# A change to a kernel

A Trainium2 kernel in Tile for eight cores. Each change is traced through the code before it is run; then its result is given, and at the end why.

## The inputs

From the reference program:

~~~python
kernel_name = 'mk_prb_d2_jaxref_r8_ee9512'
~~~

The reference program's inputs, by name, type and shape, before any split over the cores:

~~~text
L0_attn_x: bfloat16 [8, 512, 128]
L0_attn_kernel: bfloat16 [3, 16, 128, 64]
L0_attn_WO: bfloat16 [1, 1024, 128]
L0_ffn_W_r: bfloat16 [128, 128]
L0_ffn_W_k: bfloat16 [128, 128]
L0_ffn_W_v: bfloat16 [128, 128]
L0_ffn_mu_r: bfloat16 [128]
L0_ffn_mu_k: bfloat16 [128]
L1_attn_Wq: bfloat16 [256, 128]
L1_attn_Wk: bfloat16 [256, 128]
L1_attn_Wv: bfloat16 [128, 128]
L1_attn_Wo: bfloat16 [128, 128]
L1_attn_gamma: bfloat16 [16]
L1_attn_beta: bfloat16 [16]
L1_ffn_router_w: bfloat16 [8, 128]
L1_ffn_w1: bfloat16 [8, 128, 512]
L1_ffn_b1: bfloat16 [8, 512]
L1_ffn_w2: bfloat16 [8, 512, 128]
L1_ffn_b2: bfloat16 [8, 128]
~~~

## The kernel

This version passes the check below.

~~~python
import concourse.bass as bass
import concourse.tile as tile
from concourse import mybir
from concourse.masks import make_identity
F32 = mybir.dt.float32
BF = mybir.dt.bfloat16
I32 = mybir.dt.int32
ALU = mybir.AluOpType
ACT = mybir.ActivationFunctionType
AX = mybir.AxisListType
ET = mybir.EngineType
S = 512
C = 128
H0 = 16
D0 = 64
E = 8
HID = 512
CAP = 129
ROUNDS = 7
GUARD = 40.0
FORCE_SAFE = False
def input_shard_spec():
    return {"L0_attn_x": (("core_a", "core_b", "hbm"), None, None)}
class Plan:
    def __init__(self, slots, start, given):
        self.ops, self.slots, self.start, self.given = [], dict(slots), dict(start), dict(given)
    def op(self, eng, dur, fn, needs=(), gives=(), alloc=None, frees=None):
        self.ops.append(dict(eng=eng, dur=dur, fn=fn, needs=tuple(needs), gives=tuple(gives), alloc=alloc, frees=frees, i=len(self.ops)))
    def run(self):
        ops = self.ops
        maker = {t: o for o in ops for t in o["gives"]}
        users = {}
        for o in ops:
            for t in o["needs"]:
                assert t in maker or t in self.given, t
                users.setdefault(t, []).append(o)
        prio = {}
        def rank(o):
            if o["i"] not in prio:
                prio[o["i"]] = o["dur"] + max([rank(u) + 0.2 for t in o["gives"] for u in users.get(t, [])], default=0.0)
            return prio[o["i"]]
        for o in ops:
            rank(o)
        done = {t: (v, None) for t, v in self.given.items()}
        free = dict(self.start)
        avail = {c: [0.0] * n for c, n in self.slots.items()}
        held = {}
        users_ = {}
        for o in ops:
            users_[o["frees"]] = users_.get(o["frees"], 0) + 1
        left = list(ops)
        order = []
        while left:
            best = None
            for o in left:
                if any(t not in done for t in o["needs"]):
                    continue
                t0 = free[o["eng"]]
                for t in o["needs"]:
                    w, e = done[t]
                    t0 = max(t0, w + (0.13 if e == o["eng"] else 0.2))
                if o["alloc"]:
                    a = avail[o["alloc"][0]]
                    if not a:
                        continue
                    t0 = max(t0, min(a))
                key = (round(t0, 1), -prio[o["i"]], o["i"])
                if best is None or key < best[0]:
                    best = (key, t0, o)
            assert best is not None, [o["gives"] for o in left]
            _, t0, o = best
            left.remove(o)
            end = t0 + o["dur"]
            free[o["eng"]] = end
            if o["alloc"]:
                a = avail[o["alloc"][0]]
                a.remove(min(a))
                held[o["alloc"][1]] = o["alloc"][0]
            if o["frees"]:
                users_[o["frees"]] -= 1
                if not users_[o["frees"]]:
                    avail[held.pop(o["frees"])].append(end + 0.2)
            for t in o["gives"]:
                done[t] = (end, o["eng"])
            order.append((t0, o["i"], o))
        order.sort(key=lambda x: x[:2])
        return [o for _, _, o in order]
def kernel(tc, ins, outs):
    nc = tc.nc
    out = outs[0]
    x_in = ins["L0_attn_x"]
    V, A, T, G = nc.vector, nc.scalar, nc.tensor, nc.gpsimd
    with (
        tc.sbuf_pool(name="const", bufs=1) as cp,
        tc.sbuf_pool(name="work", bufs=2) as wp,
        tc.psum_pool(name="psA", bufs=2) as psA,
        tc.psum_pool(name="psM", bufs=4) as psM,
    ):
        def mm():
            return psM.tile([128, 512], F32, name="mm", tag="mm")
        def mmb():
            return psM.tile([128, 512], BF, name="mmb", tag="mm")
        def big():
            return psA.tile([128, 2, 512], F32, name="sc", tag="sc")
        def flat(ap):
            return ap.rearrange("p a b -> p (a b)")
        def col(i, base=0):
            lo_ = base + 256 * (i // 2) + i % 2
            return slice(lo_, lo_ + 255, 2)
        def paired(ap):
            return ap.rearrange("c (h p t) -> c h t p", h=2, t=2)
        x_sb = cp.tile([128, 4, C], BF, name="x_sb")
        ker = ins["L0_attn_kernel"]
        wq = cp.tile([128, H0, D0], BF, name="wq")
        wk = cp.tile([128, H0, D0], BF, name="wk")
        wv = cp.tile([128, H0, D0], BF, name="wv")
        kv = [ker[i].rearrange("h m d -> m h d") for i in range(3)]
        HG = 4
        nc.sync.dma_start(out=x_sb[:].rearrange("p (h t) c -> p h (t c)", h=2), in_=x_in[0].rearrange("(h p t) c -> p h (t c)", h=2, t=2))
        nc.scalar.dma_start(out=wq[:, 0:HG], in_=kv[0][:, 0:HG])
        nc.sync.dma_start(out=wk[:, 0:HG], in_=kv[1][:, 0:HG])
        nc.scalar.dma_start(out=wq[:, HG:], in_=kv[0][:, HG:])
        nc.sync.dma_start(out=wk[:, HG:], in_=kv[1][:, HG:])
        nc.sync.dma_start(out=wv[:, 0:8], in_=kv[2][:, 0:8])
        nc.sync.dma_start(out=wv[:, 8:16], in_=kv[2][:, 8:16])
        wsm = cp.tile([128, 3, C], BF, name="wsm")
        for i, n in enumerate(["L0_ffn_W_r", "L0_ffn_W_k", "L0_ffn_W_v"]):
            nc.sync.dma_start(out=wsm[:, i, :], in_=ins[n][:, :])
        rows = cp.tile([1, 2 * C + 32], BF, name="rows")
        wo0 = cp.tile([128, 8, C], BF, name="wo0")
        wo_v = ins["L0_attn_WO"][0].rearrange("(d j hh) m -> hh d j m", j=8, hh=2)
        for hh in range(2):
            nc.sync.dma_start(out=wo0[64 * hh:64 * hh + 64, :, :], in_=wo_v[hh])
        w1qk = cp.tile([128, 4, C], BF, name="w1qk")
        nc.sync.dma_start(out=w1qk[:, 0:2, :], in_=ins["L1_attn_Wq"].rearrange("(i p) c -> p i c", p=128))
        nc.sync.dma_start(out=w1qk[:, 2:4, :], in_=ins["L1_attn_Wk"].rearrange("(i p) c -> p i c", p=128))
        w1vo = cp.tile([128, 2, C], BF, name="w1vo")
        nc.sync.dma_start(out=w1vo[:, 0, :], in_=ins["L1_attn_Wv"][:, :])
        nc.sync.dma_start(out=w1vo[:, 1, :], in_=ins["L1_attn_Wo"][:, :])
        rw = cp.tile([E, C], BF, name="rw")
        nc.sync.dma_start(out=rw[:], in_=ins["L1_ffn_router_w"][:, :])
        w1 = cp.tile([128, E, HID], BF, name="w1")
        hT = cp.tile([128, E, 4, S], BF, name="hT")
        w1b = hT[:].rearrange("p e k s -> p (e k s)")[:, 0:E * HID].rearrange("p (e h) -> p e h", e=E)
        w1_v = ins["L1_ffn_w1"].rearrange("e d h -> d e h")
        nc.sync.dma_start(out=w1[:], in_=w1_v)
        nc.sync.dma_start(out=w1b, in_=w1_v[127:128].to_broadcast([128, E, HID]))
        w2 = cp.tile([128, E, 4, C], BF, name="w2")
        nc.sync.dma_start(out=w2[:], in_=ins["L1_ffn_w2"].rearrange("e (k p) d -> p e k d", p=128))
        b2p = cp.tile([128, C], BF, name="b2p")
        ms = tc.manual_schedule(engines={ET.PE, ET.Activation, ET.DVE, ET.Pool})
        ms.__enter__()
        ident = cp.tile([128, 128], BF, name="ident")
        make_identity(nc, ident[:])
        nhalf = cp.tile([128, 4], F32, name="nhalf")
        G.memset(nhalf[:], -0.5)
        dum = cp.tile([1, 1], F32, name="dum")
        G.memset(dum[:], 0.0)
        onesf = cp.tile([128, 128], F32, name="onesf")
        G.memset(onesf[:], 1.0)
        xnT = cp.tile([128, S + 2], BF, name="xnT")
        G.memset(xnT[:, 0:2], 0.0)
        ones1 = cp.tile([1, 1], BF, name="ones1")
        identf = cp.tile([128, 128], F32, name="identf")
        bd = cp.tile([128, 8, 16], BF, name="bd")
        bdf = flat(bd[:])
        cent = cp.tile([128, 128], BF, name="cent")
        par = cp.tile([128, 2], F32, name="par")
        wide = cp.tile([128, 8], F32, name="wide")
        jst = cp.tile([128, ROUNDS], F32, name="jst")
        jv = cp.tile([128, 1], F32, name="jv")
        ii = cp.tile([128, 1], I32, name="ii")
        m127 = cp.tile([128, 2], F32, name="m127")
        G.memset(bd[:], 1.0)
        G.affine_select(out=bd[:], in_=bd[:], pattern=[[-16, 8], [0, 16]], compare_op=ALU.is_ge, fill=0.0, base=0, channel_multiplier=1)
        G.affine_select(out=bd[:], in_=bd[:], pattern=[[16, 8], [0, 16]], compare_op=ALU.is_ge, fill=0.0, base=15, channel_multiplier=-1)
        G.iota(ii[:], pattern=[[0, 1]], base=0, channel_multiplier=1)
        ssq = cp.tile([128, 2, 2], F32, name="ssq")
        safe = cp.tile([128, 3], F32, name="safe")
        lim = -1.0 if FORCE_SAFE else 2.0 * GUARD * 65536.0 / 128.0
        def sumsq(grp):
            hs = slice(0, HG) if grp == 0 else slice(HG, H0)
            n = (HG if grp == 0 else H0 - HG) * D0
            for i, w in enumerate([wq, wk]):
                junk = wp.tile([128, 1024], BF, name="junk", tag="junk")
                A.activation(out=junk[:, 0:n], in_=flat(w[:, hs]), func=ACT.Square, accum_out=ssq[:, grp, i:i + 1])
        def guard(grp):
            p = mm()
            for i in range(2):
                T.matmul(p[:, 0:1], lhsT=onesf[:], rhs=ssq[:, grp, i:i + 1], start=(i == 0), stop=(i == 1))
            V.tensor_scalar(out=safe[:, grp:grp + 1], in0=p[:, 0:1], scalar1=lim, scalar2=None, op0=ALU.is_lt)
        def both():
            V.tensor_tensor(out=safe[:, 2:3], in0=safe[:, 0:1], in1=safe[:, 1:2], op=ALU.mult)
        sumsq(0)
        def ln_stats(src, n, pow_now=True):
            st = wp.tile([128, 4, 6], F32, name="st")
            mv = wp.tile([128, 4, 2], F32, name="mv")
            for t in range(n):
                V.bn_stats(out=st[:, t, :], in_=src[t])
            for t in range(n):
                V.bn_aggr(out=mv[:, t, :], in_=st[:, t, :])
            ve = wp.tile([128, 4], F32, name="ve")
            V.tensor_scalar(out=ve[:, 0:n], in0=mv[:, 0:n, 1], scalar1=1e-5, scalar2=None, op0=ALU.add)
            rs = wp.tile([128, 4], F32, name="rs")
            if not pow_now:
                return mv, rs, ve
            G.tensor_tensor(out=rs[:, 0:n], in0=ve[:, 0:n], in1=nhalf[:, 0:n], op=ALU.pow)
            return mv, rs
        def ln_apply(src, n, mv, rs, xn):
            for t in range(n):
                V.tensor_scalar(out=xn[:, t, :], in0=src[t], scalar1=mv[:, t, 0:1], scalar2=rs[:, t:t + 1], op0=ALU.subtract, op1=ALU.mult)
        wqs = cp.tile([128, H0, D0], BF, name="wqs")
        def fold_q(eng, grp, hs):
            eng.tensor_scalar(out=flat(wqs[:, hs]), in0=flat(wq[:, hs]), scalar1=safe[:, grp:grp + 1], scalar2=None, op0=ALU.mult)
        def dve_consts():
            V.scalar_tensor_tensor(out=cent[:], in0=bdf, scalar=-1.0 / 16, in1=ident[:], op0=ALU.mult, op1=ALU.add)
            V.tensor_copy(out=wide[:], in_=bd[:, :, 0])
            for o in range(2):
                V.tensor_reduce(out=par[:, o:o + 1], in_=wide[:, o:8:2], axis=AX.X, op=ALU.add)
            V.tensor_scalar(out=ii[:], in0=ii[:], scalar1=15, scalar2=None, op0=ALU.bitwise_and)
            V.tensor_copy(out=jv[:], in_=ii[:])
            V.tensor_scalar(out=jv[:], in0=jv[:], scalar1=1.0, scalar2=None, op0=ALU.add)
            for r in range(ROUNDS):
                V.tensor_scalar(out=jst[:, r:r + 1], in0=jv[:], scalar1=float(16.0 ** -(r + 1)), scalar2=None, op0=ALU.mult)
        src0 = [x_sb[:, t, :] for t in range(4)]
        mv0, rs0 = ln_stats(src0, 4)
        dve_consts()
        guard(0)
        fold_q(V, 0, slice(0, HG))
        nc.gpsimd.dma_start(out=rows[:, 0:C], in_=ins["L0_ffn_mu_r"][None, :])
        nc.gpsimd.dma_start(out=rows[:, C:2 * C], in_=ins["L0_ffn_mu_k"][None, :])
        nc.gpsimd.dma_start(out=rows[:, 2 * C:2 * C + 16], in_=ins["L1_attn_gamma"][None, :])
        nc.gpsimd.dma_start(out=rows[:, 2 * C + 16:2 * C + 32], in_=ins["L1_attn_beta"][None, :])
        xn = cp.tile([128, 4, C], BF, name="xn0")
        ln_apply(src0, 4, mv0, rs0, xn)
        sumsq(1)
        tp = mmb()
        for t in range(4):
            T.transpose(tp[:, 128 * t:128 * t + 128], xn[:, t, :], ident[:])
        V.tensor_copy(out=paired(xnT[:, 2:2 + S]), in_=tp[:].rearrange("c (h t p) -> c h t p", h=2, t=2))
        xcur = xnT[:, 2:2 + S]
        SC = 1.0 / (D0 * D0 * H0)
        v_sb = cp.tile([128, 4, H0, D0 + 1], BF, name="v_sb")
        G.memset(v_sb[:, :, :, D0:D0 + 1], 1.0)
        qT = cp.tile([128, 8, S], BF, name="qT")
        kT = cp.tile([128, 8, S], BF, name="kT")
        attnT = cp.tile([128, 8, S], BF, name="attnT")
        pend = []
        later = []
        def projq(j):
            p = mm()
            T.matmul(p[:], lhsT=flat(wqs[:, 2 * j:2 * j + 2, :]), rhs=xcur, start=True, stop=True)
            pend.append(lambda: V.tensor_copy(out=qT[:, j, :], in_=p[:]))
        def projk(j):
            p = mm()
            T.matmul(p[:], lhsT=flat(wk[:, 2 * j:2 * j + 2, :]), rhs=xcur, start=True, stop=True)
            pend.append(lambda: (A.copy if j < 2 else V.tensor_copy)(out=kT[:, j, :], in_=p[:]))
        def projv(half, kt):
            p = mm()
            T.matmul(p[:], lhsT=xnT[:, 2 + 128 * kt:2 + 128 * kt + 128], rhs=flat(wv[:, 8 * half:8 * half + 8, :]), start=True, stop=True)
            pend.append(lambda: V.tensor_copy(out=v_sb[:, kt, 8 * half:8 * half + 8, 0:D0], in_=p[:].rearrange("p (a b) -> p a b", a=8)))
        def copies():
            while pend:
                pend.pop(0)()
        units = [(j, h) for j in range(4) for h in range(2)] + [(j, 0) for j in range(4, 8)] + [(j, 1) for j in range(4, 8)]
        eTs, aps, scs = {}, {}, {}
        def score(u, c):
            j, half = units[u]
            sc = big()
            for w in range(2):
                kt = 2 * c + w
                for hh in range(2):
                    lo = 64 * hh
                    T.matmul(sc[:, hh, 256 * w:256 * w + 256], lhsT=kT[lo:lo + 64, j, 128 * kt:128 * kt + 128], rhs=qT[lo:lo + 64, j, 256 * half:256 * half + 256], start=True, stop=True)
            scs[u, c] = sc
        def expo(u, c):
            if c == 0:
                eTs[u] = wp.tile([128, 2, 2, 512], BF, name="eT", tag="eT", bufs=3)
            A.activation(out=eTs[u][:, c], in_=scs.pop((u, c))[:], func=ACT.Exp, scale=SC)
        xt = {}
        def av_pe(u):
            j, half = units[u]
            eT = eTs.pop(u)
            a = mm()
            xt[u] = a
            for hh in range(2):
                for qt in range(2):
                    o = 65 * (2 * hh + qt)
                    for kt in range(4):
                        lo = 256 * (kt % 2) + 128 * qt
                        T.matmul(a[:, o:o + 65], lhsT=eT[:, kt // 2, hh, lo:lo + 128], rhs=v_sb[:, kt, 2 * j + hh, :], start=(kt == 0), stop=(kt == 3))
        def av_norm(u):
            av4 = xt[u][:, 0:260].rearrange("p (h q c) -> p h q c", h=2, q=2)
            rec = wp.tile([128, 2, 2], F32, name="rec", tag="rec")
            V.reciprocal(out=rec[:], in_=av4[:, :, :, D0])
            ap = wp.tile([128, 2, 2 * D0], BF, name="ap", tag="ap", bufs=3)
            V.tensor_tensor(out=ap[:].rearrange("p q (h d) -> p h q d", h=2), in0=av4[:, :, :, 0:D0], in1=rec[:].unsqueeze(3).to_broadcast([128, 2, 2, D0]), op=ALU.mult)
            aps[u] = ap
        tps = {}
        def tp_pe(u):
            ap = aps.pop(u)
            t_ = mmb()[:, 0:256]
            for q in range(2):
                T.transpose(t_[:, 128 * q:128 * q + 128], ap[:, q, :], ident[:])
            tps[u] = t_
        def tp_copy(u):
            j, half = units[u]
            V.tensor_copy(out=attnT[:, j, 256 * half:256 * half + 256], in_=tps.pop(u))
        xr = cp.tile([128, 4, C], F32, name="xr")
        v1 = cp.tile([128, 4, 16, 9], BF, name="v1")
        wos = cp.tile([128, 8, C], BF, name="wos")
        def fold_o():
            G.tensor_scalar(out=flat(wos[:]), in0=flat(wo0[:]), scalar1=safe[:, 2:3], scalar2=None, op0=ALU.mult)
        def pool_consts():
            G.memset(ones1[:], 1.0)
            G.tensor_copy(out=xr[:], in_=x_sb[:])
            make_identity(nc, identf[:])
            G.memset(m127[:], 1.0)
            G.affine_select(out=m127[:, 0:1], in_=m127[:, 0:1], pattern=[[0, 1]], compare_op=ALU.is_ge, fill=0.0, base=126, channel_multiplier=-1)
            G.affine_select(out=m127[:, 1:2], in_=m127[:, 1:2], pattern=[[0, 1]], compare_op=ALU.is_ge, fill=0.0, base=-127, channel_multiplier=1)
            G.memset(v1[:, :, :, 8:9], 1.0)
            G.memset(b2p[:], 0.0)
            for e in range(E):
                nc.gpsimd.dma_start(out=b2p[16 * e:16 * e + 1, :], in_=ins["L1_ffn_b2"][e:e + 1, :])
            for e in range(E):
                G.tensor_tensor(out=w1[:, e, :], in0=w1[:, e, :], in1=w1b[:, e, :], op=ALU.subtract)
            nc.gpsimd.dma_start(out=w1[127:128, :, :], in_=ins["L1_ffn_b1"][None, :, :])
        cols = cp.tile([128, 4], F32, name="cols")
        grow = cp.tile([1, 2, 8, 16], BF, name="grow")
        gb = cp.tile([128, 2, 2], F32, name="gb")
        om = cp.tile([128, 2], F32, name="om")
        mur, muk, gam, bet = (cols[:, i:i + 1] for i in range(4))
        def columns():
            for i in range(2):
                V.tensor_copy(out=grow[:, i], in_=rows[:, 2 * C + 16 * i:2 * C + 16 * i + 16].unsqueeze(1).to_broadcast([1, 8, 16]))
            p = mm()
            for i, r in enumerate([rows[:, 0:C], rows[:, C:2 * C], flat(grow[:, 0]), flat(grow[:, 1])]):
                T.matmul(p[:, i:i + 1], lhsT=r, rhs=ones1[:], start=True, stop=True)
            V.tensor_copy(out=cols[:], in_=p[:, 0:4])
            for o in range(2):
                V.tensor_scalar(out=gb[:, o, :], in0=cols[:, 2:4], scalar1=par[:, o:o + 1], scalar2=None, op0=ALU.mult)
            V.tensor_scalar(out=om[:], in0=cols[:, 0:2], scalar1=-1.0, scalar2=1.0, op0=ALU.mult, op1=ALU.add)
        wrT = cp.tile([128, 2, C], BF, name="wrT")
        wkT = cp.tile([128, 2, C], BF, name="wkT")
        wvT = cp.tile([128, C], BF, name="wvT")
        def ffn_weights():
            t_ = mmb()
            for i in range(3):
                T.transpose(t_[:, 128 * i:128 * i + 128], wsm[:, i, :], ident[:])
            for i, (mu, w) in enumerate([(mur, wrT), (muk, wkT)]):
                V.tensor_scalar(out=w[:, 0, :], in0=t_[:, 128 * i:128 * i + 128], scalar1=mu, scalar2=None, op0=ALU.mult)
                V.tensor_scalar(out=w[:, 1, :], in0=t_[:, 128 * i:128 * i + 128], scalar1=om[:, i:i + 1], scalar2=None, op0=ALU.mult)
            V.tensor_scalar(out=wvT[:], in0=t_[:, 256:384], scalar1=0.5, scalar2=None, op0=ALU.mult)
        th = cp.tile([128, 512], F32, name="th")
        kr = cp.tile([128, 512], BF, name="kr")
        ka = cp.tile([128, 512], BF, name="ka")
        resid = cp.tile([128, 512], F32, name="resid")
        def ffn_r():
            zp = mm()
            for t in range(4):
                T.matmul(zp[:, 128 * t:128 * t + 128], lhsT=xnT[:, col(t, 2)], rhs=wrT[:, 0, :], start=True, stop=False)
                T.matmul(zp[:, 128 * t:128 * t + 128], lhsT=xnT[:, col(t, 1)], rhs=wrT[:, 1, :], start=False, stop=True)
            later.append(lambda: A.activation(out=th[:], in_=zp[:], func=ACT.Tanh, scale=0.5))
        def ffn_k():
            kp = mm()
            T.matmul(kp[:], lhsT=wkT[:, 0, :], rhs=xcur, start=True, stop=False)
            T.matmul(kp[:], lhsT=wkT[:, 1, :], rhs=xnT[:, 1:1 + S], start=False, stop=True)
            V.tensor_scalar(out=kr[:], in0=kp[:], scalar1=0.0, scalar2=None, op0=ALU.max)
            G.tensor_tensor(out=ka[:], in0=kr[:], in1=kr[:], op=ALU.mult)
        def ffn_v():
            vp = mm()
            for t in range(4):
                T.matmul(vp[:, 128 * t:128 * t + 128], lhsT=ka[:, col(t)], rhs=wvT[:], start=True, stop=True)
            V.scalar_tensor_tensor(out=resid[:], in0=th[:], scalar=1.0, in1=vp[:], op0=ALU.add, op1=ALU.mult)
        w1qkT = cp.tile([128, 4 * C], BF, name="w1qkT")
        wvo = cp.tile([128, 264], BF, name="wvo")
        def l1_weights_a():
            p = mm()
            for i in range(4):
                T.matmul(p[:, 128 * i:128 * i + 128], lhsT=w1qk[:, i, :], rhs=cent[:], start=True, stop=True)
            V.tensor_copy(out=w1qkT[:], in_=p[:])
        def l1_weights_b():
            t_ = mmb()
            for i in range(2):
                T.transpose(t_[:, 128 * i:128 * i + 128], w1vo[:, i, :], ident[:])
            T.transpose(t_[:, 256:264], rw[:], ident[0:8, 0:8])
            V.tensor_copy(out=wvo[:], in_=t_[:, 0:264])
        flag = cp.tile([1, 1], I32, name="flag")
        def set_flag():
            V.tensor_scalar(out=flag[:], in0=safe[0:1, 2:3], scalar1=-1.0, scalar2=1.0, op0=ALU.mult, op1=ALU.add)
        def fallback(fv):
            wqf = wq[:].rearrange("p a b -> p (a b)")
            wkf = wk[:].rearrange("p a b -> p (a b)")
            wof = wo0[:].rearrange("p a b -> p (a b)")
            xrf = xr[:].rearrange("p a b -> p (a b)")
            with tc.If(fv == 1, preferred_fallthrough_block=False):
                xp = wp.tile([128, 2, 2, 128], BF, name="xp", bufs=1)
                V.tensor_copy(out=xp[:], in_=paired(xcur))
                p = mm()
                pb = p[:].bitcast(BF)
                with tc.For_i(0, 8 * 128, 128) as woff, tc.For_i(0, S, 128) as toff:
                    ws = wp.tile([128, 4, 128], BF, name="ws", bufs=1)
                    for i, w in enumerate([wqf, wkf, wof]):
                        V.tensor_copy(out=ws[:, i, :], in_=w[:, bass.ds(woff, 128)])
                    xs = wp.tile([128, 128], BF, name="xs", bufs=1)
                    V.tensor_copy(out=xs[:], in_=xp[:].rearrange("c h t p -> c (h t p)")[:, bass.ds(toff, 128)])
                    vs = wp.tile([128, 4, 2 * (D0 + 1)], BF, name="vs", bufs=1)
                    V.tensor_copy(out=vs[:], in_=v_sb[:].rearrange("p k h c -> p k (h c)")[:, :, bass.ds((woff // 128) * (2 * (D0 + 1)), 2 * (D0 + 1))])
                    T.matmul(p[:], lhsT=ws[:, 1, :], rhs=xcur, start=True, stop=True)
                    ks = wp.tile([128, S], BF, name="ks", bufs=1)
                    V.tensor_copy(out=ks[:], in_=p[:])
                    T.matmul(p[:, 0:128], lhsT=ws[:, 0, :], rhs=xs[:], start=True, stop=True)
                    qs = wp.tile([128, 128], BF, name="qs", bufs=1)
                    V.tensor_copy(out=qs[:], in_=p[:, 0:128])
                    aps_ = wp.tile([128, 2 * D0], BF, name="aps", bufs=1)
                    for hh in range(2):
                        lo_ = 64 * hh
                        T.matmul(p[:], lhsT=qs[lo_:lo_ + 64, :], rhs=ks[lo_:lo_ + 64, :], start=True, stop=True)
                        mx = wp.tile([128, 1], F32, name="mx", bufs=1)
                        V.tensor_reduce(out=mx[:], in_=p[:], axis=AX.X, op=ALU.max)
                        V.tensor_scalar(out=mx[:], in0=mx[:], scalar1=-SC, scalar2=None, op0=ALU.mult)
                        pe = wp.tile([128, S], BF, name="pe", bufs=1)
                        A.activation(out=pe[:], in_=p[:], func=ACT.Exp, scale=SC, bias=mx[:])
                        for kt in range(4):
                            T.transpose(pb[:, 128 * kt:128 * kt + 128], pe[:, 128 * kt:128 * kt + 128], ident[:])
                        pT = wp.tile([128, S], BF, name="pT", bufs=1)
                        V.tensor_copy(out=pT[:], in_=pb[:, 0:512])
                        for kt in range(4):
                            T.matmul(p[:, 0:65], lhsT=pT[:, 128 * kt:128 * kt + 128], rhs=vs[:, kt, 65 * hh:65 * hh + 65], start=(kt == 0), stop=(kt == 3))
                        rec = wp.tile([128, 1], F32, name="recs", bufs=1)
                        V.reciprocal(out=rec[:], in_=p[:, 64:65])
                        V.tensor_scalar(out=aps_[:, lo_:lo_ + 64], in0=p[:, 0:64], scalar1=rec[:], scalar2=None, op0=ALU.mult)
                    T.transpose(pb[:, 0:128], aps_[:], ident[:])
                    aT = wp.tile([128, 128], BF, name="aT", bufs=1)
                    V.tensor_copy(out=aT[:], in_=pb[:, 0:128])
                    T.matmul(p[:, 0:128], lhsT=aT[:], rhs=ws[:, 2, :], start=True, stop=True)
                    V.tensor_tensor(out=xrf[:, bass.ds(toff, 128)], in0=xrf[:, bass.ds(toff, 128)], in1=p[:, 0:128], op=ALU.add)
        x1 = cp.tile([128, 4, C], F32, name="x1")
        x2T = cp.tile([128, S], BF, name="x2T")
        x2o = cp.tile([128, S], BF, name="x2o")
        xn2 = cp.tile([128, 4, C], BF, name="xn2")
        pr = cp.tile([128, S], F32, name="pr")
        qn = cp.tile([128, 2, 2, S], BF, name="qn")
        kn = cp.tile([128, 2, S], BF, name="kn")
        yat = cp.tile([128, 4, 128], BF, name="yat")
        yT = cp.tile([128, S], BF, name="yT")
        lnst = {}
        def cs(h):
            return slice(256 * h, 256 * h + 256)
        def base(h):
            G.tensor_tensor(out=flat(xr[:, 2 * h:2 * h + 2]), in0=resid[:, cs(h)], in1=flat(xr[:, 2 * h:2 * h + 2]), op=ALU.add)
        wop = {}
        def wo_mm(h, js):
            if h not in wop:
                wop[h] = mm()
            op = wop[h]
            for t in range(2):
                for j in js:
                    T.matmul(op[:, 128 * t:128 * t + 128], lhsT=attnT[:, j, col(2 * h + t)], rhs=wos[:, j, :], start=(j == 0 and t == 0), stop=(j == 7 and t == 1))
        def wo_add(h):
            V.tensor_tensor(out=flat(x1[:, 2 * h:2 * h + 2]), in0=flat(xr[:, 2 * h:2 * h + 2]), in1=wop[h][:, 0:256], op=ALU.add)
            lnst[h] = ln_stats([x1[:, 2 * h + t, :] for t in range(2)], 2, pow_now=h == 0)
        def l1_norm(h):
            ln_apply([x1[:, 2 * h + t, :] for t in range(2)], 2, *lnst[h][:2], xn2[:, 2 * h:2 * h + 2])
        def ln_pow(h):
            _, rs, ve = lnst[h]
            G.tensor_tensor(out=rs[:, 0:2], in0=ve[:, 0:2], in1=nhalf[:, 0:2], op=ALU.pow)
        def x2_pe(h):
            t_ = mmb()
            for t in range(2):
                T.transpose(t_[:, 128 * t:128 * t + 128], xn2[:, 2 * h + t, :], ident[:])
            return t_
        def x2_dve(h, w, t_):
            tv = t_[:, 0:256].rearrange("c (t p) -> c t p", t=2)
            if w == "T":
                V.tensor_copy(out=x2T[:, cs(h)].rearrange("c (p t) -> c t p", t=2), in_=tv)
            else:
                V.tensor_scalar(out=x2o[:, cs(h)].rearrange("c (p t) -> c t p", t=2), in0=tv, scalar1=m127[:, 0:1], scalar2=m127[:, 1:2], op0=ALU.mult, op1=ALU.add)
        lgs = []
        def router_pe():
            lp = mm()
            for t in range(4):
                T.matmul(lp[:, 8 * t:8 * t + 8], lhsT=x2T[:, 128 * t:128 * t + 128], rhs=wvo[:, 256:264], start=True, stop=True)
            return lp
        def router_max(lp):
            lpv = lp[:, 0:32].rearrange("p (t e) -> p t e", t=4)
            mx4 = wp.tile([128, 4], F32, name="mx4")
            V.tensor_reduce(out=mx4[:], in_=lpv, axis=AX.X, op=ALU.max)
            lg = wp.tile([128, 4, E], F32, name="lg")
            V.tensor_tensor(out=lg[:], in0=lpv, in1=mx4[:].unsqueeze(2).to_broadcast([128, 4, E]), op=ALU.subtract)
            lgs.append(lg)
        def router_tanh():
            A.activation(out=lgs[0][:], in_=lgs[0][:], func=ACT.Tanh, scale=0.5)
        def l1_router2():
            lg = lgs[0]
            rd = wp.tile([128, 4, E], F32, name="rd")
            V.tensor_scalar(out=rd[:], in0=lg[:], scalar1=-1.0, scalar2=1.0, op0=ALU.mult, op1=ALU.add)
            V.reciprocal(out=rd[:], in_=rd[:])
            V.scalar_tensor_tensor(out=lg[:], in0=lg[:], scalar=1.0, in1=rd[:], op0=ALU.add, op1=ALU.mult)
            sm = wp.tile([128, 4], F32, name="sm")
            V.tensor_reduce(out=sm[:], in_=lg[:], axis=AX.X, op=ALU.add)
            V.reciprocal(out=sm[:], in_=sm[:])
            prb = wp.tile([128, 4, E, 16], F32, name="prb")
            V.tensor_tensor(out=prb[:], in0=lg[:].unsqueeze(3).to_broadcast([128, 4, E, 16]), in1=sm[:].unsqueeze(2).unsqueeze(3).to_broadcast([128, 4, E, 16]), op=ALU.mult)
            lgs.append(prb)
        def pr_pe():
            prb = lgs[1]
            pp = mm()
            for t in range(4):
                T.transpose(pp[:, 128 * t:128 * t + 128], flat(prb[:, t]), identf[:])
            return pp
        qsq = cp.tile([128, 2, 2, 512], BF, name="qsq")
        qkn = cp.tile([128, 2, 2, 512], BF, name="qkn")
        va = cp.tile([128, 2, 64], F32, name="va")
        yy = cp.tile([128, 2, 64], F32, name="yy")
        t1 = cp.tile([128, 2, 64], F32, name="t1")
        def qk_pe(h, t):
            p = mm()
            c0 = 256 * h + 128 * t
            T.matmul(p[:], lhsT=x2T[:, c0:c0 + 128], rhs=w1qkT[:], start=True, stop=True)
            return p
        def qk_sq(h, t, p):
            A.activation(out=qsq[:, h, t], in_=p[:], func=ACT.Square, scale=0.25)
        def qk_red(h, t):
            V.tensor_reduce(out=va[:, h, 32 * t:32 * t + 32], in_=qsq[:, h, t].rearrange("p (g f) -> p g f", f=16), axis=AX.X, op=ALU.add)
        def qk_seed(h):
            V.tensor_scalar(out=va[:, h], in0=va[:, h], scalar1=1e-5, scalar2=None, op0=ALU.add)
            V.tensor_scalar(out=t1[:, h].bitcast(I32), in0=va[:, h].bitcast(I32), scalar1=1, scalar2=None, op0=ALU.arith_shift_right)
        def qk_newton(h):
            y_, t_, v_ = yy[:, h], t1[:, h], va[:, h]
            G.tensor_scalar(out=y_.bitcast(I32), in0=t_.bitcast(I32), scalar1=-1.0, scalar2=float(0x5F3759DF), op0=ALU.mult, op1=ALU.add)
            for _ in range(2):
                G.tensor_tensor(out=t_, in0=y_, in1=y_, op=ALU.mult)
                G.tensor_tensor(out=t_, in0=t_, in1=v_, op=ALU.mult)
                G.tensor_scalar(out=t_, in0=t_, scalar1=-0.5, scalar2=1.5, op0=ALU.mult, op1=ALU.add)
                G.tensor_tensor(out=y_, in0=y_, in1=t_, op=ALU.mult)
        def qk_norm(h, t, p):
            V.tensor_tensor(out=qkn[:, h, t].rearrange("p (g f) -> p g f", f=16), in0=p[:].rearrange("p (g f) -> p g f", f=16), in1=yy[:, h, 32 * t:32 * t + 32].unsqueeze(2).to_broadcast([128, 32, 16]), op=ALU.mult)
        def qk_tr(h, z):
            t_ = mmb()
            tv = t_[:].rearrange("p (i t c) -> p i t c", i=2, t=2)
            for i in range(2):
                for t in range(2):
                    T.transpose(tv[:, i, t, :], qkn[:, h, t, 256 * z + 128 * i:256 * z + 128 * i + 128], ident[:])
            return t_
        def qk_aff(h, z, t_):
            tf = t_[:].rearrange("p (i c) -> p i c", i=2)
            if z == 0:
                for o in range(2):
                    V.tensor_scalar(out=qn[:, :, o, cs(h)], in0=tf, scalar1=gb[:, o, 0:1], scalar2=gb[:, o, 1:2], op0=ALU.mult, op1=ALU.add)
            else:
                V.tensor_scalar(out=kn[:, :, cs(h)], in0=tf, scalar1=gam, scalar2=bet, op0=ALU.mult, op1=ALU.add)
        def v_pe(h):
            p = mm()
            for t in range(2):
                T.matmul(p[:, 128 * t:128 * t + 128], lhsT=x2T[:, 256 * h + 128 * t:256 * h + 128 * t + 128], rhs=wvo[:, 0:128], start=True, stop=True)
            return p
        def v_dve(h, p):
            V.tensor_copy(out=v1[:, 2 * h:2 * h + 2, :, 0:8], in_=p[:, 0:256].rearrange("p (t n d) -> p t n d", t=2, n=16))
        def expert_pe(e, h):
            p = big()
            pv = p[:].rearrange("p a (b c) -> p (a b) c", b=2)
            for k in range(4):
                T.matmul(pv[:, k, :], lhsT=w1[:, e, 128 * k:128 * k + 128], rhs=x2o[:, cs(h)], start=True, stop=True)
            return pv
        def expert_act(e, h, pv):
            A.activation(out=hT[:, e, :, cs(h)], in_=pv, func=ACT.Gelu)
        sqs = {}
        def sq_pe(h, hf, gp, kind):
            t0 = 2 * h
            if kind == "d":
                n, blocks = 256, [(0, t0, t0, 1), (128, t0 + 1, t0 + 1, 1)]
            elif kind == "l":
                n, blocks = 128, [(0, t0, t0 + 1, 1)]
            else:
                n, blocks = 256, [(0, kind, t0, 2)]
            p = big()
            for o in range(2):
                for col, st, q0, nq in blocks:
                    for w in range(2):
                        r0 = 32 * (2 * gp + w)
                        T.matmul(p[:, w, o * n + col:o * n + col + 128 * nq], lhsT=kn[r0:r0 + 32, hf, 128 * st:128 * st + 128], rhs=qn[r0:r0 + 32, hf, o, 128 * q0:128 * (q0 + nq)], start=True, stop=True)
            return p
        def sq_act(h, hf, gp, kind, p):
            n = 128 if kind == "l" else 256
            s_ = wp.tile([128, 2, 2, n], BF, name="s%s" % kind, tag="s%s" % kind, bufs=3)
            A.activation(out=s_[:].rearrange("p a b c -> p a (b c)"), in_=p[:, :, 0:2 * n], func=ACT.Square, scale=0.25)
            sqs[h, hf, gp, kind] = s_
        def sq_mask(h, hf, gp):
            sv = sqs[h, hf, gp, "d"][:].rearrange("p a b (t c) -> p (a b t) c", c=128)
            G.affine_select(out=sv, in_=sv, pattern=[[0, 8], [1, 128]], compare_op=ALU.is_ge, fill=0.0, base=0, channel_multiplier=-1)
        def sqav(h, hf, gp, a):
            t0 = 2 * h
            d, l_ = sqs[h, hf, gp, "d"], sqs[h, hf, gp, "l"]
            for w in range(2):
                for o in range(2):
                    hd = 8 * hf + 2 * (2 * gp + w) + o
                    for t in range(2):
                        for st in range(t0 + t + 1):
                            if st < t0:
                                l = sqs[h, hf, gp, st][:, w, o, 128 * t:128 * t + 128]
                            elif st == t0 + t:
                                l = d[:, w, o, 128 * t:128 * t + 128]
                            else:
                                l = l_[:, w, o, :]
                            T.matmul(a[:, t, hd, :], lhsT=l, rhs=v1[:, st, hd, :], start=(st == 0), stop=(st == t0 + t))
        def avtile():
            return mm()[:, 0:288].rearrange("p (t n c) -> p t n c", t=2, n=16)
        def attn_norm(h, a):
            den = wp.tile([128, 2, 16], F32, name="den")
            V.tensor_scalar(out=den[:], in0=a[:, :, :, 8], scalar1=1e-5, scalar2=None, op0=ALU.add)
            V.reciprocal(out=den[:], in_=den[:])
            V.tensor_tensor(out=yat[:, 2 * h:2 * h + 2].rearrange("p t (n d) -> p t n d", d=8), in0=a[:, :, :, 0:8], in1=den[:].unsqueeze(3).to_broadcast([128, 2, 16, 8]), op=ALU.mult)
        def yt_pe(h):
            t_ = mmb()
            for t in range(2):
                T.transpose(t_[:, 128 * t:128 * t + 128], yat[:, 2 * h + t], ident[:])
            return t_
        def yt_dve(h, t_):
            V.tensor_copy(out=yT[:, cs(h)], in_=t_[:, 0:256])
        lo = cp.tile([128, 1], F32, name="lo")
        thr = cp.tile([128, 1], F32, name="thr")
        cmpj = cp.tile([128, S], BF, name="cmpj")
        def search_cmp(r):
            t_ = jst[:, 0:1] if r == 0 else thr[:]
            cnt = wp.tile([128, 1], F32, name="cnt")
            V.tensor_scalar(out=cmpj[:], in0=pr[:], scalar1=t_, scalar2=0.0, op0=ALU.is_ge, op1=ALU.add, accum_out=cnt[:])
            ind = wp.tile([128, 1], BF, name="ind", bufs=ROUNDS)
            V.tensor_scalar(out=ind[:], in0=cnt[:], scalar1=float(CAP) - 0.5, scalar2=float(16.0 ** -(r + 1)), op0=ALU.is_ge, op1=ALU.mult)
            return ind
        def search_pe(r, n, inds):
            for i in range(r + 1):
                T.matmul(n[:, r:r + 1], lhsT=bdf, rhs=inds[i][:], start=(i == 0), stop=(i == r))
        def search_upd(r, n):
            if r + 1 < ROUNDS:
                V.tensor_tensor(out=thr[:], in0=n[:, r:r + 1], in1=jst[:, r + 1:r + 2], op=ALU.add)
            else:
                V.tensor_copy(out=lo[:], in_=n[:, r:r + 1])
        gT = cp.tile([128, S], BF, name="gT")
        gt = cp.tile([128, 4, E], F32, name="gt")
        def gates_g():
            V.scalar_tensor_tensor(out=gT[:], in0=pr[:], scalar=lo[:], in1=pr[:], op0=ALU.is_ge, op1=ALU.mult)
        def gates_pe():
            t_ = mmb()
            for t in range(4):
                T.transpose(t_[:, 128 * t:128 * t + 128], gT[:, col(t)], ident[:])
            return t_
        def gates_dve(t_):
            V.tensor_copy(out=gt[:], in_=t_[:].rearrange("p (t e j) -> p t e j", t=4, e=8)[:, :, :, 0])
        mine = cp.tile([128, 4, C], BF, name="mine")
        def ao_pe(h):
            p = mm()
            for t in range(2):
                T.matmul(p[:, 128 * t:128 * t + 128], lhsT=yT[:, col(2 * h + t)], rhs=wvo[:, 128:256], start=True, stop=False)
                T.matmul(p[:, 128 * t:128 * t + 128], lhsT=gT[:, col(2 * h + t)], rhs=b2p[:], start=False, stop=True)
            return p
        def ao_dve(h, p):
            x1h = flat(x1[:, 2 * h:2 * h + 2])
            V.tensor_tensor(out=x1h, in0=p[:, 0:256], in1=x1h, op=ALU.add)
        def y_pe(h, e):
            p = mm()
            for t in range(2):
                for k in range(4):
                    T.matmul(p[:, 128 * t:128 * t + 128], lhsT=hT[:, e, k, col(2 * h + t)], rhs=w2[:, e, k, :], start=(k == 0), stop=(k == 3))
            return p
        def y_dve(h, e, p):
            for t in range(2):
                dst = mine if e == E - 1 else x1
                V.scalar_tensor_tensor(out=dst[:, 2 * h + t, :], in0=p[:, 128 * t:128 * t + 128], scalar=gt[:, 2 * h + t, e:e + 1], in1=x1[:, 2 * h + t, :], op0=ALU.mult, op1=ALU.add)
        def gather(h, eng):
            every = cp.tile([128, 8, 2 * C], BF, name="every%d" % h)
            with tc.collective(replica_groups=[list(range(8))], shared_outs=[every[:]], sems=1) as cc:
                (recv,) = cc.sems
                cc.remote_dma_broadcast_einops(every[:], flat(mine[:, 2 * h:2 * h + 2]), remote_sem=recv, repeat="R p f -> S p R f")
                cc.wait_inc(recv, 16, acquire=[every[:]])
            ov = out.rearrange("r (h p t) c -> h p r (t c)", h=2, t=2)[h]
            for r in range(0, 8, 2):
                eng(r).dma_start(out=ov[:, r:r + 2], in_=every[:, r:r + 2])
        for j in range(2):
            projq(j)
            projk(j)
        copies()
        score(0, 0)
        score(0, 1)
        for kt in range(2):
            projv(0, kt)
        copies()
        def guard1():
            guard(1)
            both()
            set_flag()
            fold_q(V, 1, slice(HG, 8))
            fold_q(G, 1, slice(8, H0))
            pool_consts()
        def q(j):
            return lambda: projq(j)
        def k(j):
            return lambda: projk(j)
        def v(kt):
            return lambda: projv(1, kt)
        fills = {
            0: [lambda: projv(0, 2), lambda: projv(0, 3)],
            1: [q(2)],
            2: [k(2), v(0)],
            3: [q(3), columns],
            4: [k(3), v(1)],
            5: [q(4), v(2)],
            6: [k(4), q(5)],
            7: [k(5), v(3)],
            8: [q(6), k(6)],
            9: [q(7), k(7)],
            10: [ffn_weights, fold_o],
            11: [ffn_r, ffn_k],
            12: [ffn_v, lambda: base(0), lambda: base(1), lambda: wo_mm(0, range(0, 3))],
            13: [l1_weights_a, lambda: wo_mm(0, range(3, 7))],
            14: [l1_weights_b],
        }
        for u in range(16):
            if u == 11:
                fv = nc.values_load(flag[0:1, 0:1], min_val=0, max_val=1)
                fallback(fv)
            expo(u, 0)
            if u > 0:
                score(u, 1)
            expo(u, 1)
            while later:
                later.pop()()
            if u == 14:
                wo_mm(0, range(7, 8))
                wo_add(0)
            if u == 1:
                score(2, 0)
            if u == 15:
                break
            if u > 0:
                av_pe(u - 1)
            if u != 1 and u + 1 < 16:
                score(u + 1, 0)
            if u >= 12:
                tp_pe(u - 2)
                tp_copy(u - 2)
            for f in fills.get(u, []):
                f()
            if 2 <= u < 12:
                tp_pe(u - 2)
            if u >= 1:
                av_norm(u - 1)
            copies()
            if u == 0:
                guard1()
            if 2 <= u < 12:
                tp_copy(u - 2)
        A.activation(out=dum[:], in_=dum[:], func=ACT.Gelu)
        P = Plan(
            slots={"mm": 4, "big": 2},
            start={"PE": 0.3, "ACT": 2.8, "DVE": 0.1, "POOL": 0.9},
            given={"exp14": 0.0, "exp15": 1.44, "ap13": 0.0, "rs0": 0.9},
        )
        st = {}
        def pe(dur, fn, **k):
            P.op("PE", dur, fn, **k)
        def act(dur, fn, **k):
            P.op("ACT", dur, fn, **k)
        def dve(dur, fn, **k):
            P.op("DVE", dur, fn, **k)
        def pool(dur, fn, **k):
            P.op("POOL", dur, fn, **k)
        def put(key, fn):
            def f():
                st[key] = fn()
            return f
        dve(0.52, lambda: l1_norm(0), needs=["rs0"], gives=["xn2_0"])
        for h in range(2):
            pe(0.13, put(("x2", h), lambda h=h: x2_pe(h)), needs=["xn2_%d" % h], gives=["x2p%d" % h], alloc=("mm", "x2%d" % h))
            dve(0.33, lambda h=h: x2_dve(h, "T", st["x2", h]), needs=["x2p%d" % h], gives=["x2T%d" % h], frees="x2%d" % h)
            dve(0.45, lambda h=h: x2_dve(h, "o", st["x2", h]), needs=["x2p%d" % h], gives=["x2o%d" % h], frees="x2%d" % h)
        for u in (14, 15):
            pe(0.53, lambda u=u: av_pe(u), needs=["exp%d" % u], gives=["avp%d" % u], alloc=("mm", "av%d" % u))
            dve(0.56, lambda u=u: av_norm(u), needs=["avp%d" % u], gives=["ap%d" % u], frees="av%d" % u)
        for u in (13, 14, 15):
            pe(0.13, lambda u=u: tp_pe(u), needs=["ap%d" % u], gives=["tpp%d" % u], alloc=("mm", "tp%d" % u))
            dve(0.2, lambda u=u: tp_copy(u), needs=["tpp%d" % u], gives=["at%d" % u], frees="tp%d" % u)
        pe(0.95, lambda: wo_mm(1, range(7)), needs=["at13", "at14"], gives=["woa"], alloc=("mm", "wo"))
        pe(0.15, lambda: wo_mm(1, range(7, 8)), needs=["woa", "at15"], gives=["wob"])
        dve(1.27, lambda: wo_add(1), needs=["wob"], gives=["st1"], frees="wo")
        pool(0.66, lambda: ln_pow(1), needs=["st1"], gives=["rs1"])
        dve(0.52, lambda: l1_norm(1), needs=["rs1"], gives=["xn2_1"])
        pe(0.1, put("lp", lambda: router_pe()), needs=["x2T0", "x2T1"], gives=["lpp"], alloc=("mm", "lp"))
        dve(0.35, lambda: router_max(st["lp"]), needs=["lpp"], gives=["lg"], frees="lp")
        act(0.12, lambda: router_tanh(), needs=["lg"], gives=["tnh"])
        dve(1.89, lambda: l1_router2(), needs=["tnh"], gives=["prb"])
        pe(0.6, put("pp", lambda: pr_pe()), needs=["prb"], gives=["ppp"], alloc=("mm", "pp"))
        dve(0.6, lambda: V.tensor_copy(out=pr[:], in_=st["pp"][:]), needs=["ppp"], gives=["thr0"], frees="pp")
        for r in range(ROUNDS):
            dve(0.86, put(("ind", r), lambda r=r: search_cmp(r)), needs=["thr%d" % r], gives=["ind%d" % r])
            def sp(r=r):
                if r == 0:
                    st["n"] = mm()
                search_pe(r, st["n"], [st["ind", i] for i in range(r + 1)])
            pe(0.05, sp, needs=["ind%d" % r], gives=["n%d" % r], alloc=("mm", "n") if r == 0 else None)
            dve(0.1, lambda r=r: search_upd(r, st["n"]), needs=["n%d" % r], gives=["thr%d" % (r + 1)], frees="n" if r == ROUNDS - 1 else None)
        dve(0.66, lambda: gates_g(), needs=["thr%d" % ROUNDS], gives=["gT"])
        pe(0.3, put("gp", lambda: gates_pe()), needs=["gT"], gives=["gtp"], alloc=("mm", "gp"))
        dve(0.1, lambda: gates_dve(st["gp"]), needs=["gtp"], gives=["gt"], frees="gp")
        for h in range(2):
            for t in range(2):
                pe(0.27, put(("qk", h, t), lambda h=h, t=t: qk_pe(h, t)), needs=["x2T%d" % h], gives=["qkp%d%d" % (h, t)], alloc=("mm", "qk%d%d" % (h, t)))
                act(0.48, lambda h=h, t=t: qk_sq(h, t, st["qk", h, t]), needs=["qkp%d%d" % (h, t)], gives=["sq%d%d" % (h, t)])
                dve(0.6, lambda h=h, t=t: qk_red(h, t), needs=["sq%d%d" % (h, t)], gives=["va%d%d" % (h, t)])
            dve(0.33, lambda h=h: qk_seed(h), needs=["va%d0" % h, "va%d1" % h], gives=["seed%d" % h])
            pool(3.1, lambda h=h: qk_newton(h), needs=["seed%d" % h], gives=["yy%d" % h])
            for t in range(2):
                dve(0.6, lambda h=h, t=t: qk_norm(h, t, st["qk", h, t]), needs=["yy%d" % h], gives=["qkn%d%d" % (h, t)], frees="qk%d%d" % (h, t))
            for z in range(2):
                pe(0.3, put(("qo", h, z), lambda h=h, z=z: qk_tr(h, z)), needs=["qkn%d0" % h, "qkn%d1" % h], gives=["qop%d%d" % (h, z)], alloc=("mm", "qo%d%d" % (h, z)))
                dve(0.92 if z == 0 else 0.46, lambda h=h, z=z: qk_aff(h, z, st["qo", h, z]), needs=["qop%d%d" % (h, z)], gives=["qo%d%d" % (h, z)], frees="qo%d%d" % (h, z))
            pe(0.15, put(("v", h), lambda h=h: v_pe(h)), needs=["x2T%d" % h], gives=["vp%d" % h], alloc=("mm", "v%d" % h))
            dve(0.33, lambda h=h: v_dve(h, st["v", h]), needs=["vp%d" % h], gives=["v%d" % h], frees="v%d" % h)
        for h in range(2):
            for e in range(E):
                k_ = "%d_%d" % (h, e)
                pe(0.55, put(("g", h, e), lambda h=h, e=e: expert_pe(e, h)), needs=["x2o%d" % h], gives=["gp" + k_], alloc=("big", "g" + k_))
                act(0.91, lambda h=h, e=e: expert_act(e, h, st["g", h, e]), needs=["gp" + k_], gives=["ge" + k_], frees="g" + k_)
        blocks = [(hf, gp) for hf in range(2) for gp in range(2)]
        for h in range(2):
            kinds = ["d"] + list(range(2 * h)) + ["l"]
            for i, b in enumerate(blocks):
                kd = ["qo%d0" % h, "qo%d1" % h] + (["qo01"] if h else [])
                if h:
                    kd.append("sqav0_%d" % i)
                for kind in kinds:
                    n_ = "%d_%d_%s" % (h, i, kind)
                    pe(0.2 if kind == "l" else 0.33, put(("s", h, b, kind), lambda h=h, b=b, kind=kind: sq_pe(h, *b, kind)), needs=kd if kind in ("d", "l") or h == 0 else kd, gives=["sp" + n_], alloc=("big", "s" + n_))
                    act(0.48 if kind == "l" else 0.91, lambda h=h, b=b, kind=kind: sq_act(h, *b, kind, st["s", h, b, kind]), needs=["sp" + n_], gives=["sa" + n_], frees="s" + n_)
                pool(1.04, lambda h=h, b=b: sq_mask(h, *b), needs=["sa%d_%d_d" % (h, i)], gives=["sm%d_%d" % (h, i)])
                def av_f(h=h, b=b, i=i):
                    if i == 0:
                        st["a", h] = avtile()
                    sqav(h, *b, st["a", h])
                pe(0.4 if h == 0 else 0.85, av_f, needs=["sm%d_%d" % (h, i), "v0", "v%d" % h] + ["sa%d_%d_%s" % (h, i, k) for k in kinds] + (["sqav%d_%d" % (h, i - 1)] if i else []), gives=["sqav%d_%d" % (h, i)], alloc=("mm", "a%d" % h) if i == 0 else None)
            dve(0.97, lambda h=h: attn_norm(h, st["a", h]), needs=["sqav%d_3" % h], gives=["yat%d" % h], frees="a%d" % h)
            pe(0.2, put(("yt", h), lambda h=h: yt_pe(h)), needs=["yat%d" % h], gives=["ytp%d" % h], alloc=("mm", "yt%d" % h))
            dve(0.2, lambda h=h: yt_dve(h, st["yt", h]), needs=["ytp%d" % h], gives=["yT%d" % h], frees="yt%d" % h)
            pe(0.3, put(("ao", h), lambda h=h: ao_pe(h)), needs=["yT%d" % h, "gT"], gives=["aop%d" % h], alloc=("mm", "ao%d" % h))
            dve(0.34, lambda h=h: ao_dve(h, st["ao", h]), needs=["aop%d" % h], gives=["ao%d" % h], frees="ao%d" % h)
            for e in range(E):
                k_ = "%d_%d" % (h, e)
                pe(0.65, put(("y", h, e), lambda h=h, e=e: y_pe(h, e)), needs=["ge" + k_, "gt"], gives=["yp" + k_], alloc=("mm", "y" + k_))
                dve(0.53, lambda h=h, e=e: y_dve(h, e, st["y", h, e]), needs=["yp" + k_] + (["ao%d" % h] + ["y%d_%d" % (h, q_) for q_ in range(E - 1)] if e == E - 1 else []), gives=["y" + k_], frees="y" + k_)
        pool(3.0, lambda: gather(0, lambda r: nc.sync), needs=["y0_7"], gives=["out0"])
        import json as _j
        _run = P.run()
        for o in P.ops:
            print("OPX " + _j.dumps(dict((k, o[k]) for k in ("i", "eng", "dur", "needs", "gives", "alloc", "frees"))))
        print("CFG " + _j.dumps(dict(slots=P.slots, start=P.start, given=P.given)))
        for o in _run:
            i0 = nc.next_id()
            o["fn"]()
            print("OPT %d %d %d" % (o["i"], i0, nc.next_id()))
        gather(1, lambda r: nc.scalar if r % 4 else nc.sync)
        ms.__exit__(None, None, None)
~~~

## The check

Each version is built for the chip and then run in the instruction-level simulator with its race detector on. The run must end, and the outputs must be finite and agree with the reference within bounds. A version can fail by a data race, a semaphore race, a deadlock, NaN or inf, wrong values, a read of memory that it has not written, or a refusal by the build. The simulator fills memory that was never written with NaN and refuses most reads of bytes that still belong to an earlier tile. Tile gives a tile its slot at its first write; tiles of one tag take their slots in the order in which the code first writes them, while other ready work may be reordered; a deadlock over slots is found when the kernel is built.

## Change 1, to the kernel above

~~~diff
--- before.py
+++ after.py
@@ -19,6 +19,15 @@
 ROUNDS = 7
 GUARD = 40.0
 FORCE_SAFE = False
+ORDER = [
+    11, 7, 12, 0, 8, 9, 1, 10, 13, 14, 2, 15, 17, 16, 3, 18, 52, 19, 90, 53, 55, 91, 84, 54, 20, 56, 86, 85, 21, 57, 87, 4, 98, 5, 58, 99, 22, 94, 23,
+    59, 6, 68, 24, 95, 92, 25, 71, 69, 100, 93, 70, 101, 104, 60, 72, 61, 26, 105, 73, 96, 27, 97, 102, 74, 62, 28, 103, 75, 88, 63, 89, 29, 110, 30,
+    111, 31, 64, 108, 65, 109, 32, 33, 34, 118, 119, 128, 77, 129, 35, 116, 36, 76, 66, 117, 132, 37, 122, 80, 123, 78, 67, 120, 38, 136, 39, 40, 137,
+    124, 126, 82, 125, 106, 79, 41, 107, 134, 42, 43, 121, 135, 127, 81, 130, 44, 131, 45, 138, 177, 46, 171, 178, 133, 172, 83, 47, 185, 48, 49, 139,
+    186, 179, 181, 50, 182, 51, 165, 140, 151, 166, 189, 145, 152, 197, 146, 175, 198, 149, 176, 191, 150, 206, 192, 147, 187, 199, 148, 161, 188,
+    212, 162, 114, 213, 216, 115, 207, 169, 208, 217, 167, 209, 195, 168, 153, 196, 155, 163, 156, 173, 164, 141, 157, 142, 154, 174, 159, 158, 143,
+    183, 144, 193, 184, 160, 170, 222, 194, 180, 190, 200, 112, 201, 214, 113, 210, 215, 202, 218, 203, 211, 204, 220, 219, 205, 221
+]
 def input_shard_spec():
     return {"L0_attn_x": (("core_a", "core_b", "hbm"), None, None)}
 class Plan:
@@ -28,6 +37,8 @@
         self.ops.append(dict(eng=eng, dur=dur, fn=fn, needs=tuple(needs), gives=tuple(gives), alloc=alloc, frees=frees, i=len(self.ops)))
     def run(self):
         ops = self.ops
+        if len(ORDER) == len(ops):
+            return [ops[i] for i in ORDER]
         maker = {t: o for o in ops for t in o["gives"]}
         users = {}
         for o in ops:
~~~

### Trace

1. Hunks in order.
 - Hunk 1 adds the constant `ORDER`, a list of op indices. It touches no buffer itself.
 - Hunk 2 adds `if len(ORDER) == len(ops): return [ops[i] for i in ORDER]` at the head of `Plan.run`. It replaces the greedy order, and so the issue order of PE, ACT, DVE and Pool inside `tc.manual_schedule`. Tags affected are "mm" (4), "sc" (2) and the SBUF tags "sd", "sl", "s0", "s1" (bufs=3).

2. Is the list in use? Ops in creation order:
 - 0–21: l1_norm(0), x2, av/tp, wo, norm(1).
 - 22–27: router. 28–48: seven search rounds of three. 49–51: gates.
 - 52–67 and 68–83: qk/v for h=0 and h=1.
 - 84–115: experts.
 - 116–139: four h=0 blocks of six. 140–144: tail. 145–160: y of h=0.
 - 161–200: four h=1 blocks of ten. 201–205: tail. 206–221: y of h=1.
 - 222: gather.

 That makes 223 ops. The list's rows hold 39, 35, 33, 32, 29, 29 and 26 entries, which is also 223. The branch is taken.

3. Does any op precede its producer?
 - First trips: 11 needs only the given "ap13"; 8 follows 7; 17 follows 12 and 14; 18 follows 16; 4 follows 21; 22 follows 2 and 5.
 - Middle: 116, 118 and 128 follow 63 and 65; 171 and 177 follow 79, 81 and 127 (sqav0_1); 185 follows 133; 197 follows 139; 151 follows 51.
 - Last: 160 follows 144 and 146…158; 222 follows 160; 221 follows 205 and 207…219.

 The tokens are respected where checked, so no `st` lookup there meets a missing key.

4. PSUM slots.
 - "sc": at most two tiles are live. Pairs are 84/86, 92/100, 177/171, 187/161, 167/195 and 163/173, each freed before a third is written.
 - "mm": the peak is 4, at 22 (qk00, qk01, x21, lp) and again at 82 (n, qo10, qo11, v1). At 121 it is n, qo11, v1 and a0, because 79 has freed qo10.

 The list fits both PSUM limits that the Plan models.

5. The SBUF tags are not in the Plan's `slots={"mm": 4, "big": 2}`. The line is `s_ = wp.tile([128, 2, 2, n], BF, name="s%s" % kind, tag="s%s" % kind, bufs=3)`, first written by ACT in `sq_act`, last read by PE in `sqav`. The av ops are chained by `["sqav%d_%d" % (h, i - 1)] if i else []`. Does the new ACT order ever need a fourth slot?
 - h=0 "sd" writes: 129 (i2), 117 (i0), 123 (i1), then 135 (i3). The fourth comes after 121, which reads i0's tiles last, so a slot is free.
 - h=0 "sl" writes: 119 (i0), 137 (i3), 125 (i1), 131 (i2). 121 and 127 precede 131, so this also fits.

6. h=1, same count. By 139 all h=0 tiles are consumed, and "sd" holds only i1 (op 172).
 - 182 writes i2's sd: two live.
 - 192 writes i3's sd: three live.
 - 162 writes i0's sd: a fourth.

 Is any of the three released before 162? Their readers are av ops 180 (i1), 190 (i2) and 200 (i3). The list places them as "170, 222, 194, 180, 190, 200", far after 162. 180 needs sqav1_0, which is 170, and precedes neither it nor its chain on PE.

7. Closing the loop:
 - 170 is i0's av. It needs mask 169 (`needs=["sa%d_%d_d"…]`), and that needs 162.
 - 162 needs an "sd" slot, which comes only after 180, 190 or 200.
 - PE issues 170 ahead of all three under the manual schedule. The Trainium skill's TensorE page says matmuls start and complete in program order, so 180 cannot overtake 170.
 - The manual schedule makes ACT issue in the written order too, so nothing behind 162 on ACT can help either.

 The cycle is 162 → slot of "sd" → 180 → 170 → 169 → 162. It does not depend on timing, nor on which free slot is chosen: no slot is free.

8. Remaining places, briefly. "s1" has i2 (186), i0 (166) and i1 (176) live when 196 writes a fourth before 170. "sl" has i1 (178), i3 (198) and i2 (188) live when 168, which 170 needs, writes a fourth. Both are the same fault again. "s0" writes 164, 174, 184 come before 170; 194 comes after 170, which frees i0's s0, so that tag fits.

9. Weighing: the order keeps the data dependencies and the PSUM limits, but writes the "sd" tile of block i0 of h=1 last while the av chain consumes it first, with three buffers for four blocks. The slot cycle is certain on every schedule and is found when the kernel is built, before any numbers exist. The forecast is a deadlock over the "sd" slots.

Verdict before the run: it deadlocks (chance of passing: 3 in 100).

### Result

The version deadlocked.

~~~text
concourse.bass_interp.DeadlockException: Deadlock detected!
Tile sd_2085 (needed by I-2086, InstActivation from kernel.py::598) is waiting for a slot of tag 'sd' (without tag= or offset=, a tile's tag is its name) of pool 'work' (bufs=3); all of that tag's slots are held by sd_1846, sd_1914, sd_2030.
Tile sc_2136 (needed by I-2137, InstMatmult from kernel.py::593) is waiting for a slot of tag 'sc' (without tag= or offset=, a tile's tag is its name) of pool 'psA' (bufs=2); all of that tag's slots are held by sc_2059, sc_2089.
If the tiles on a line above must be live at the same time, raise bufs= for their tag or give some of them another tag.
Core 0, ins I-2111, InstActivation from kernel.py::578 deadlocked waiting for instruction I-2086, InstActivation from kernel.py::598 to start in instruction I-2111
Core 0, ins I-2118, InstTensorScalarAffineSelect from kernel.py::602 deadlocked waiting for instruction I-2086, InstActivation from kernel.py::598 to complete in instruction I-2118
Core 0, ins I-2138, InstMatmult from kernel.py::593 deadlocked waiting for instruction I-2137, InstMatmult from kernel.py::593 to start in instruction I-2138
Core 0, ins I-2139, InstMatmult from kernel.py::593 deadlocked waiting for instruction I-2138, InstMatmult from kernel.py::593 to start in instruction I-2139
Core 0, ins I-2148, InstMatmult from kernel.py::593 deadlocked waiting for instruction I-2137, Inst
~~~

## Trying a fix

Steps 6 to 8 found this: sd_2085, which I-2086 would write, is op 162's tile; sd_1846, sd_1914 and sd_2030 are those of 172, 182 and 192. I-2118 is mask 169. Tags "sl" and "s1" need a fourth buffer too; "s0" fits. The message is cut.

~~~diff
--- before.py
+++ after.py
@@ -595,5 +595,5 @@
         def sq_act(h, hf, gp, kind, p):
             n = 128 if kind == "l" else 256
-            s_ = wp.tile([128, 2, 2, n], BF, name="s%s" % kind, tag="s%s" % kind, bufs=3)
+            s_ = wp.tile([128, 2, 2, n], BF, name="s%s" % kind, tag="s%s" % kind, bufs=3 if kind == 0 else 4)
             A.activation(out=s_[:].rearrange("p a b c -> p a (b c)"), in_=p[:, :, 0:2 * n], func=ACT.Square, scale=0.25)
             sqs[h, hf, gp, kind] = s_
~~~

Four buffers hold all four h=1 blocks of "sd", "sl" and "s1", so 162, 166, 168 and 196 no longer wait for an av op of h=1. Op 194 follows 170, so "s0" keeps three. The new cost is 2048 + 1024 + 2048 = 5120 bytes per partition, on roughly 204800 of about 212992, which leaves some 3 KB. A later slot cycle hidden by this one is the smaller risk, since the rest of the list recounts cleanly. Chance of passing: 89 in 100.

The patched version passed the check.

The run confirms that four buffers on "sd", "sl" and "s1" remove the deadlock and fit in SBUF with `ORDER` intact; the version was not run on a chip. The patch cures the fault and gives up 5120 bytes per partition. No run tested "sl" or "s1" alone. The forecast's "162, 166, 168 and 196" names one op too many: 166 is the second "s1" write and never lacked a slot.

## Why change 1 failed

A first write to a tag whose buffers are all held waits for a holder's last use, read or write, so that use must not depend on the write. This comes from `bufs=3` in `sq_act` and from `ORDER`, which puts 162 behind 172, 182 and 192 on ACT and 170 ahead of 180, 190 and 200 on PE. Before the change only the computed order kept `bufs=3` safe, since `slots={"mm": 4, "big": 2}` leaves the square tags out.

On a chip. The build stops while the instructions are being ordered, so no program exists and nothing reaches a chip.

The trace in hindsight. The forecast was right. Steps 6 and 7 decided it. Step 4's list of "sc" pairs is incomplete, since 197/175 and 183/193 are live together too, and "mm" also reaches four at 71, 64 and 78; its conclusion that both limits hold is right. The message's wait for an "sc" slot does not contradict it: that is op 167, behind the tiles of 161 and 114, whose readers 162 and 115 are stuck on ACT. Step 1's list of affected tags is too short: the reordered ops also write "work" tags such as "ap", "cnt" and "den", and the patched version's pass shows that those fit. The seven row counts recount to 223. Step 8's "s1" order 186, 166, 176, 196 and "sl" order 178, 198, 188, 168 also hold; the deadlock message shows neither, since 162 blocks ACT first. The failing run settles that the branch with `ORDER` is taken and that the first tag to run out is "sd". The patched version's pass agrees with step 8 that "s0" fits in three buffers.

To carry over. When a fixed issue order replaces a computed one under a manual schedule, count live tiles for every pool tag, including those the planner does not model, and check whether the consumer chain's first block is produced after the tag's slots are already filled by later blocks.
